# A change to a kernel

A Trainium2 kernel in raw Bass. Each change is traced through the code before it is run; then its result is given, and at the end why.

## The inputs

From the reference program:

~~~python
kernel_name = 'mk_gnn_ffn_d2_gnn_r32_990f7c'
~~~

The reference program's inputs, by name, type and shape:

~~~text
x: float32 [3125, 256]
src: int32 [53125]
dst: int32 [53125]
edge_weight: float32 [53125]
L0_gnn_W1: float32 [256, 1024]
L0_gnn_b1: float32 [1024]
L0_gnn_gamma: float32 [1024]
L0_gnn_beta: float32 [1024]
L0_gnn_W2: float32 [1024, 256]
L0_gnn_b2: float32 [256]
L0_ffn_router_w: float32 [8, 256]
L0_ffn_w1: float32 [8, 256, 256]
L0_ffn_b1: float32 [8, 256]
L0_ffn_w2: float32 [8, 256, 256]
L0_ffn_b2: float32 [8, 256]
L1_gnn_W: float32 [256, 512]
L1_gnn_b: float32 [256]
L1_ffn_gate_w: float32 [256, 16]
L1_ffn_gate_b: float32 [16]
L1_ffn_w1: float32 [16, 256, 512]
L1_ffn_b1: float32 [16, 512]
L1_ffn_w2: float32 [16, 512, 256]
L1_ffn_b2: float32 [16, 256]
L1_ffn_gamma: float32 [256]
L1_ffn_beta: float32 [256]
~~~

## The kernel

This version passes the check below. Parts that the changes do not touch are left out, as marked.

~~~python
import concourse.bass as bass
from concourse import mybir
from contextlib import ExitStack
fp32 = mybir.dt.float32
fp16 = mybir.dt.float16
i32 = mybir.dt.int32
u32 = mybir.dt.uint32
ALU = mybir.AluOpType
ACT = mybir.ActivationFunctionType
AX = mybir.AxisListType
ds = bass.ds
N = 3125
D = 256
NE = 53125
P = 125
T = N // P
DC = D // 128
# ... lines 18 to 21 left out
GROUP = 6
# ... lines 23 to 27 left out
REGION = -(-N // 128) * 128 + 128
# ... lines 29 to 35 left out
GROUP_TILES = 8
# ... lines 37 to 43 left out
def gnn_moe(nc, x, src, dst, edge_weight, L0_gnn_W1, L0_gnn_b1, L0_gnn_gamma, L0_gnn_beta, L0_gnn_W2,
            L0_gnn_b2, L0_ffn_router_w, L0_ffn_w1, L0_ffn_b1, L0_ffn_w2, L0_ffn_b2, L1_gnn_W, L1_gnn_b,
            L1_ffn_gate_w, L1_ffn_gate_b, L1_ffn_w1, L1_ffn_b1, L1_ffn_w2, L1_ffn_b2, L1_ffn_gamma,
            L1_ffn_beta, out):
# ... lines 48 to 54 stand in the diff
            return ctx.enter_context(nc.sbuf_tensor(name, shape, dt))
        stage_sems = []
        stage = [0]
        def sem(name):
            s = nc.alloc_semaphore(f"{name}_{stage[0]}")
            stage_sems.append(s)
            return s
# ... lines 62 to 66 left out
        def dram(name, shape, dt=fp32):
            return nc.dram_tensor(name, shape, dt, kind="Internal").ap()
        src_pad = dram("src_pad", [NE_LEN], i32)
        dst_pad = dram("dst_pad", [NE_LEN], i32)
        ew_pad = dram("ew_pad", [NE_LEN])
        xn16_dram = dram("xn16_dram", [N, 2 * D], fp16)
        xn_dram = dram("xn_dram", [N, D])
        rec_dram = dram("rec_dram", [NE + 128, 3])
# ... lines 75 to 87 stand in the diff
                size *= d
            flat = t[0:parts, at:at + size // 2].bitcast(fp16) if half else t[0:parts, at:at + size]
            names = "abcd"[:len(dims)]
            if len(dims) == 1:
                return flat
            return flat.rearrange(f"p ({' '.join(names)}) -> p {' '.join(names)}",
                                  **{n: d for n, d in zip(names, dims)})
        h1T = view(arena, 0, [HC, N])
        ROWS = HC * N
# ... lines 97 to 118 left out
        gb_bc = view(work, 2304, [D])
        wT = view(arena, 16384 + T * D, [2 * DC, D])
        wraw = view(arena, ROWS, [DC, 2 * D])
        ident = sb("ident", [128, 128])
        ones = sb("ones", [128, 128])
        before = sb("before", [P, P])
        node_row = sb("node_row", [128, P])
        node_base = sb("node_base", [128, T])
# ... lines 127 to 137 stand in the diff
        pad_z = view(arena, 5376, [179], 25)
        shared = sb("shared", [128, 4 * D])
        meta_src = view(shared, 0, [U, KS]).bitcast(i32)
        meta_dst = view(shared, U * KS, [U, KS]).bitcast(i32)
# ... lines 142 to 150 left out
        y_out = view(shared, 0, [2, 2, D])
        fbet_bc = view(shared, 0, [D])
        scal = sb("scal", [1, 4])
        starts = sb("starts", [1, T], i32)
        rounds = sb("rounds", [1, 3], i32)
        degree = sb("degree", [P, T])
        rdegree = sb("rdegree", [P, T])
        mean_v = sb("mean_v", [P, T])
        mv = sb("mv", [P, T, 2])
        st6 = sb("st6", [P, T, 6])
        rstd = sb("rstd", [P, T])
        bnmv = sb("bnmv", [128, HC, 2])
        bn_scale = sb("bn_scale", [128, HC])
        bn_shift = sb("bn_shift", [128, HC])
        VROWS = 3 * HC + E0 * F0 // 128 + E1 * F1 // 128
        vec_rows = view(arena, 4352, [128], VROWS)
        vecs = sb("vecs", [128, VROWS])
# ... lines 168 to 174 left out
        psum = [ctx.enter_context(nc.psum_tensor(f"bank{i}", [128, 512], fp32)) for i in range(8)]
        s_x = [sem(f"s_x{b}") for b in range(T // U)]; s_w = sem("s_w"); s_const = sem("s_const"); s_pad = sem("s_pad")
# ... lines 177 to 185 left out
            def link(ins):
                n[0] += 1
                ins.then_inc(s, 1)
                eng.wait_ge(s, n[0])
# ... lines 190 to 219 left out
        with nc.Block() as block:
# ... lines 221 to 280 left out
            def _(pool):
# ... lines 282 to 288 left out
                pool.iota(expert_row[:, :], [[1, 16]], base=0, channel_multiplier=0,
                          allow_small_or_imprecise_dtypes=True).then_inc(s_const, 1)
                pool.iota(iota_sub, [[1, NSUB + 1]], base=0, channel_multiplier=0,
                          allow_small_or_imprecise_dtypes=True).then_inc(s_const, 1)
# ... lines 293 to 296 left out
                pool.affine_select(out=ident[:, :], in_=ident[:, :], compare_op=ALU.not_equal, fill=1.0,
                                   base=0, pattern=[[-1, 128]], channel_multiplier=1).then_inc(s_const, 1)
                pool.iota(kilo, [[1024, P]], base=0, channel_multiplier=0,
                          allow_small_or_imprecise_dtypes=True).then_inc(s_const, 1)
                pool.memset(before[:, :], 1.0).then_inc(s_const, 1)
                pool.iota(iota16, [[1, 128]], base=0, channel_multiplier=0,
                          allow_small_or_imprecise_dtypes=True).then_inc(s_const, 1)
                pool.iota(node_row[:, :], [[1, P]], base=0, channel_multiplier=0,
                          allow_small_or_imprecise_dtypes=True).then_inc(s_const, 1)
                pool.iota(node_base[:, :], [[P, T]], base=0, channel_multiplier=0,
                          allow_small_or_imprecise_dtypes=True).then_inc(s_const, 1)
                pool.iota(region_row[:, :], [[REGION, 16]], base=0, channel_multiplier=0,
                          allow_small_or_imprecise_dtypes=True).then_inc(s_const, 1)
# ... lines 310 to 315 stand in the diff
                pool.affine_select(out=before[:, :], in_=before[:, :], compare_op=ALU.is_gt, fill=0.0,
                                   base=0, pattern=[[1, P]], channel_multiplier=-1).then_inc(s_const, 1)
                pool.wait_ge(s_col, 1)
                pool.wait_ge(s_recd, 32)
                for b in range(T // U):
                    nc.gpsimd.indirect_dma_start(
                        out=lists[:, b, :], out_offset=None, in_=rec_dram[:, :],
                        in_offset=bass.IndirectOffsetOnAxis(ap=first_i[:, b:b + 1], axis=0)).then_inc(s_list, 16)
                for b in range(T // U):
# ... lines 325 to 327 left out
                    for t in range(b * U, (b + 1) * U):
                        pool.wait_ge(s_hi, t + 1)
                        pool.tensor_tensor(x16[:, t, D:2 * D], tok[:, t, :], x16[:, t, 0:D], ALU.subtract).then_inc(s_lo, 1)
# ... lines 331 to 443 left out
        def first_graph_dense():
            DW = [t for t in range(T) if t % U not in (1, 3)]
            GW = [t for t in range(T) if t % U in (1, 3)]
            ND, NG = len(DW), len(GW)
            GROUP = 3
            KG = KS // GROUP
            SLOTS = 4
            CUT = (0, 4, 8, 12, 16, 19, 22, T)
            PARTS = len(CUT) - 1
# ... lines 453 to 466 left out
            def place(g):
# ... lines 468 to 701 left out
        def first_graph_general():
            GROUP = 3
# ... lines 704 to 847 left out
        def second_graph_dense():
            DW = [t for t in range(T) if t % U in (1, 3)]
            GW = [t for t in range(T) if t % U not in (1, 3)]
            ND, NG = len(DW), len(GW)
            GROUP = 3
# ... lines 853 to 856 left out
            PARTS = len(CUT) - 1
# ... lines 858 to 887 left out
            with nc.Block() as block:
# ... lines 889 to 1027 left out
                def _(act):
# ... lines 1029 to 1047 left out
                    def copies(n):
# ... lines 1049 to 1052 left out
                        for c in range(DC):
                            scaled = nc.scalar.activation(turned[n % 2][:, DC + c, :], psum[4][:, (DC + c) * P:(DC + c + 1) * P], ACT.Copy,
                                                          scale=g_col[:, c:c + 1])
# ... lines 1056 to 1075 left out
        def second_graph_general():
# ... lines 1077 to 1089 left out
            with nc.Block() as block:
# ... lines 1091 to 1115 left out
                def _(pool):
                    def body(r, g, t, w, rb):
                        pool.wait_ge(s_meta[w], (rb + 1) * META)
                        pool.sem_inc(s_went_pool, 1)
                        for j in range(KS):
# ... lines 1121 to 1123 left out
                            nc.gpsimd.indirect_dma_start(
                                out=rows[:, j, :], out_offset=None, in_=xn_dram[:, :],
                                in_offset=bass.IndirectOffsetOnAxis(ap=meta_src[:, w, j:j + 1], axis=0)).then_inc(s_row[j], 16)
# ... lines 1127 to 1192 left out
                def _(act):
# ... lines 1194 to 1199 left out
                    def body(r, g, t, w, rb):
# ... lines 1201 to 1204 left out
                        for c in range(DC):
                            scaled = nc.scalar.activation(hT[:, DC + c, :], psum[2][:, (DC + c) * P:(DC + c + 1) * P], ACT.Copy,
                                                          scale=g_col[:, c:c + 1])
                        scaled.then_inc(s_ht, 1)
                    windows(act, body, first_source)
        def dispatch(layer, E, F, w1, w2, softmax_first):
            NT = moe_tiles(E)
            FC = F // 128
            B = T // U
            first = layer == 0
# ... lines 1215 to 1228 left out
            idf = small([T, 2]); sel = small([T, 2, E]); both = small([T, E]); rank = small([T, E])
            picked = small([T, 2, E]); posf = small([T, E]); place = small([T, 2])
            cum = small([T + 1, E]); cf = small([E]); ci = small([E], dt=i32); padded = small([E])
# ... lines 1232 to 1238 stand in the diff
            s_y = sem("s_y"); s_ycopy = sem("s_ycopy"); s_x = sem("s_x"); s_st = sem("s_st"); s_var = sem("s_var")
# ... lines 1240 to 1246 stand in the diff
                    if first:
                        sp.dma_start(w2g, L0_gnn_W2.rearrange("(m p) d -> p m d", p=128)).then_inc(s_w2, 16)
                        sp.dma_start(b2g_bc, L0_gnn_b2.partition_broadcast(128)).then_inc(s_w2, 16)
                        sp.dma_start(xres[:, :, :], x.rearrange("(t p) d -> p t d", p=P)).then_inc(s_xl, 16)
# ... lines 1251 to 1255 left out
                        sp.dma_start(w2s[:, e * FC * D:(e + 1) * FC * D].rearrange("p (c d) -> p c d", c=FC),
                                     w2[e].rearrange("(c p) d -> p c d", p=128)).then_inc(s_wl, 16)
# ... lines 1258 to 1273 stand in the diff
                        for m in range(HC):
                            part = h1T[:, m, b * U * P:(b + 1) * U * P]
                            nc.scalar.activation(part, part, ACT.Relu, bias=bn_shift[:, m:m + 1],
                                                 scale=bn_scale[:, m:m + 1]).then_inc(s_norm, 1)
# ... lines 1278 to 1307 left out
                    act.wait_ge(s_shift, 1)
                    nc.scalar.activation(ex[:, :, 0:n], ex[:, :, 0:n], ACT.Exp).then_inc(s_ex, 1)
# ... lines 1310 to 1323 stand in the diff
                    def product(t):
                        if t >= 2:
# ... lines 1326 to 1353 left out
                    def ranks(b):
# ... lines 1355 to 1357 left out
                        to = psum[6 + b % 2][0:P, 0:U * E]
# ... lines 1359 to 1385 left out
                def _(dve):
# ... lines 1387 to 1400 left out
                    def normalise(b):
# ... lines 1402 to 1404 left out
                        for t in range(b * U, (b + 1) * U):
                            nc.vector.tensor_scalar(tok[:, t, :], xres[:, t, :], mv[:, t, 0:1], rstd[:, t:t + 1],
                                                    ALU.subtract, ALU.mult).then_inc(s_tok, 1)
                    def choose(b):
# ... lines 1409 to 1413 left out
                        else:
                            nc.vector.tensor_tensor(lg[:, r, :], pt, over(gateb_bc[0:P, 0:E], U), ALU.add).then_inc(s_lgr, 1)
# ... lines 1416 to 1418 left out
                        for n, t in enumerate(range(b * U, (b + 1) * U)):
                            dve.wait_ge(s_top, 2 * b * U + n + 1)
# ... lines 1421 to 1426 stand in the diff
                        dve.wait_ge(s_both, b + 1)
                        for t in range(b * U, (b + 1) * U):
                            nc.vector.tensor_tensor(cum[:, t + 1, :], cum[:, t, :], both[:, t, :], ALU.add).then_inc(s_cum, 1)
                            dve.wait_ge(s_cum, t + 1)
                    def places(b):
                        r = slice(b * U, (b + 1) * U)
                        dve.wait_ge(s_rank, b + 1)
                        nc.vector.tensor_copy(rank[:, r, :], psum[6 + b % 2][0:P, 0:U * E].rearrange("p (t e) -> p t e", e=E)).then_inc(s_rkr, 1)
# ... lines 1435 to 1439 left out
                        nc.vector.tensor_copy(pos_in[:, r, :], place[:, r, :]).then_inc(s_pos, 1)
                    if first:
# ... lines 1442 to 1444 left out
                        scale = chain(dve, s_bn)
# ... lines 1446 to 1494 left out
                    nc.vector.tensor_tensor(ex[:, :, 0:n], v8[:, :, 0:n], v8[:, :, 0:1].broadcast_to([P, T, n]), ALU.subtract).then_inc(s_shift, 1)
                    q = padded
                    s = 1
                    while s < E:
                        to = ends[s.bit_length() % 2]
                        nc.vector.tensor_copy(to[:, 0:s], q[:, 0:s]).then_inc(s_own, 1)
                        link.count[0] += 1
                        link(nc.vector.tensor_tensor(to[:, s:E], q[:, s:E], q[:, 0:E - s], ALU.add))
                        q = to
                        s *= 2
                    link(nc.vector.tensor_tensor(base, q, padded, ALU.subtract))
                    link(nc.vector.tensor_scalar(filled, q[0:1, E - 1:E], float((GROUP_TILES - 1 - tail_tiles(E)) * 128), None, ALU.add))
# ... lines 1507 to 1522 stand in the diff
                    link(nc.vector.tensor_tensor(tcmp, tcmp, over(adj, NT, 1), ALU.mult))
# ... lines 1524 to 1530 stand in the diff
                        link(nc.vector.reciprocal(zs, zs))
                        link(nc.vector.tensor_tensor(ex[:, :, 0:2], ex[:, :, 0:2], zs.unsqueeze(2).broadcast_to([P, T, 2]), ALU.mult))
# ... lines 1533 to 1537 left out
                    link(nc.vector.tensor_tensor(picked, sel, wts[:, :, :].unsqueeze(3).broadcast_to([P, T, 2, E]), ALU.mult))
                    link(nc.vector.tensor_tensor(comb, picked[:, :, 0, :], picked[:, :, 1, :], ALU.add))
        def experts_stage(layer, E, F, w1, w2, act_fn):
            NT = moe_tiles(E)
# ... lines 1542 to 1561 stand in the diff
                        experts = []
                        if engine is not None:
                            _, words = nc.values_load_multi_w_load_instructions(
                                tile_word[0:1, ds(i * (G // 4), count // 4)], engines=(engine,), min_val=0, max_val=(1 << 16) - 1)
                            experts = [eng.snap((words[w // 4] >> 4 * (w % 4)) & (E - 1)) for w in range(count)]
                        body(i, experts, count, more)
                    n = eng.value_load(tile_groups[0:1, 0:1], min_val=1, max_val=(NT - TAIL) // G)
                    with eng.Fori(0, n) as i:
                        step(i, G, True)
                    step(n, TAIL, False)
# ... lines 1572 to 1578 stand in the diff
                    if layer == 1:
                        sp.dma_start(fbet_bc, L1_ffn_beta.partition_broadcast(128)).then_inc(s_gb, 16)
                        sp.dma_start(fgam_bc[:, :], L1_ffn_gamma.partition_broadcast(128)).then_inc(s_gb, 16)
                    for e in range(early, E):
                        sp.dma_start(w2s[:, e * FC * D:(e + 1) * FC * D].rearrange("p (c d) -> p c d", c=FC),
                                     w2[e].rearrange("(c p) d -> p c d", p=128)).then_inc(s_w2l, 16)
                    def body(i, experts, count, more):
                        for w in range(count):
# ... lines 1587 to 1592 stand in the diff
                    if layer == 1:
                        sp.wait_ge(s_gb, 32)
                @block.tensor
                def _(pe):
                    def x_transposes(i, w):
                        pe.wait_ge(s_xi[w % S], (i * (G // S) + w // S + 1) * 16)
                        for c in range(DC):
# ... lines 1600 to 1605 stand in the diff
                    for w in range(S):
                        x_transposes(0, w)
                    def body(i, experts, count, more):
                        def first_product(w):
                            pe.wait_ge(s_xc, i * (G // 2) + w // 2 + 1)
                            pe.wait_ge(s_gc, i * G + w + 1)
# ... lines 1612 to 1615 left out
                        def hidden_transposes(w):
                            pe.wait_ge(s_hc, i * G + w + 1)
# ... lines 1618 to 1620 left out
                        def second_product(w):
                            pe.wait_ge(s_gc, S + i * G + w + 1)
                            pe.wait_ge(s_oc, i * (G // 2) + w // 2 + 1)
# ... lines 1624 to 1631 left out
                        for w in range(count):
                            if w + 2 < count:
                                first_product(w + 2)
                            if w + 1 < count:
# ... lines 1636 to 1641 stand in the diff
                                x_transposes(i, w + S + 1)
                    groups(pe, body, mybir.EngineType.PE)
                @block.scalar
                def _(act):
                    act.sem_inc(s_gc, S)
                    def body(i, experts, count, more):
                        if act_fn is ACT.Gelu:
                            nc.scalar.activation(scal[:, 0:1], eps[0:1, :], act_fn).then_inc(s_table, 1)
                            act.wait_ge(s_table, i + 1)
                        for w in range(count):
                            act.wait_ge(s_g, 2 + i * G + w + 1)
                            act.wait_ge(s_o2, i * G + w + 1)
# ... lines 1654 to 1659 left out
                def _(dve):
                    dve.sem_inc(s_oc, 2)
# ... lines 1662 to 1669 stand in the diff
                    for w in range(0, S, 2):
                        xT_copy(0, w)
                    def body(i, experts, count, more):
                        def hidden_copy(w):
                            dve.wait_ge(s_h, S + i * G + w + 1)
                            dve.wait_ge(s_g, i * G + w + 1)
# ... lines 1676 to 1682 stand in the diff
                        for w in range(count):
                            if w + 2 < count:
# ... lines 1685 to 1687 left out
                            elif more or w + S < count:
                                xT_copy(i, w + S)
# ... lines 1690 to 1748 stand in the diff
                        pe.wait_ge(s_v, 32)
                        for i in range(2 * DC):
# ... lines 1751 to 1754 left out
                    pe.wait_ge(s_b2, 16)
                    def first_rows(t):
                        pe.wait_ge(s_part, t + 1)
                        nc.tensor.matmul(psum[2 + t % 4][0:P, 0:D], ident[0:P, 0:P], part[:, t % 4, :], start=False, stop=True).then_inc(s_first, 1)
                    for t in range(T):
                        if t >= 2:
                            pe.wait_ge(s_cc, t - 1)
                        nc.tensor.transpose(psum[t % 2][0:E, 0:P], comb[:, t, :], ident[0:P, 0:P]).then_inc(s_ct, 1)
# ... lines 1763 to 1771 stand in the diff
                            first_rows(t - 1)
# ... lines 1773 to 1788 stand in the diff
                                             bias=eps[0:P, :]).then_inc(s_sq, 1)
                    for t in range(T):
                        weighted(t)
                        if t - 1 in BATCH[1:]:
                            roots(BATCH.index(t - 1) - 1)
                    roots(B - 1)
# ... lines 1795 to 1804 stand in the diff
                        dve.wait_ge(s_c, t + 1)
                        nc.vector.bn_stats(st6[:, t, :], result[:, t, :]).then_inc(s_st, 1)
# ... lines 1807 to 1809 left out
                        nc.vector.bn_aggr(mv[:, t, :], st6[:, t, :]).then_inc(s_var, 1)
                    def reciprocals(b):
                        dve.wait_ge(s_sq, b + 1)
                        nc.vector.reciprocal(rstd[:, BATCH[b]:BATCH[b + 1]], mean_v[:, BATCH[b]:BATCH[b + 1]]).then_inc(s_rs, 1)
                        dve.wait_ge(s_rs, b + 1)
                    def normalise(t, step):
                        if first and step == 0:
                            nc.vector.tensor_scalar(tok[:, t, :], xres[:, t, :], mv[:, t, 0:1], rstd[:, t:t + 1],
                                                    ALU.subtract, ALU.mult).then_inc(s_n, 1)
# ... lines 1819 to 1843 left out
                    for t in range(done, T + 1):
                        if t < T:
# ... lines 1846 to 1857 stand in the diff
                return view(arena, 27304, [E * DC * F]), view(arena, 0, [E * (F // 128) * D]), 0
            return view(arena, 0, [E * DC * F]), view(arena, E * DC * F, [E * (F // 128) * D]), 10
# ... lines 1860 to 1898 left out
~~~

## The check

Each version is built for the chip and then run in the instruction-level simulator with its race detector on. The run must end, and the outputs must be finite and agree with the reference within bounds. A version can fail by a data race, a semaphore race, a deadlock, NaN or inf, wrong values, a read of memory that it has not written, or a refusal by the build. The simulator fills memory that was never written with NaN and refuses most reads of bytes that still belong to an earlier tile.

## Change 1, to the kernel above

~~~diff
--- before.py
+++ after.py
@@ -48,7 +48,6 @@
     E0, E1 = L0_ffn_w1.shape[0], L1_ffn_w1.shape[0]
     F0, F1 = L0_ffn_w1.shape[2], L1_ffn_w1.shape[2]
     MOST_TILES = max(moe_tiles(E0), moe_tiles(E1))
-    SLOTS = 128 * MOST_TILES
     ctx = ExitStack()
     with ctx:
         def sb(name, shape, dt=fp32):
@@ -75,13 +74,14 @@
         ewl_dram = dram("ewl_dram", [128, NSUB])
         rowl_dram = dram("rowl_dram", [128, NSUB + 1], fp16)
         coll_dram = dram("coll_dram", [128, NSUB + 1], fp16)
-        slots_in = dram("slots_in", [max(E0, E1) * REGION, D])
-        slots_out = dram("slots_out", [SLOTS, D])
+        slots_in = dram("slots_in", [max(E0, E1) * REGION + 128, D + 2])
+        y_dram = dram("y_dram", [2 * N + 128, D])
         xres_t = sb("xres", [P, T, D + 1])
         xres = xres_t[:, :, 0:D]
-        tok = sb("tok", [P, T, D])
+        tok_t = sb("tok", [P, T, D + 2])
+        tok = tok_t[:, :, 0:D]
         arena = sb("arena", [128, 32768])
-        work = sb("work", [128, 4096])
+        work = sb("work", [128, 4104])
         def view(t, at, dims, parts=128, half=False):
             size = 1
             for d in dims:
@@ -127,11 +127,11 @@
         expert_row = sb("expert_row", [128, 16])
         region_row = sb("region_row", [128, 16])
         nibble_row = sb("nibble_row", [1, MOST_TILES])
-        zero_rows = sb("zero_rows", [128, D])
+        zero_rows = sb("zero_rows", [128, D + 2])
         comb_all = sb("comb_all", [128, T * 16])
         row_hot = [view(t, 0, [4, 128], half=True) for t in (zero_rows, comb_all)]
         iota16 = view(comb_all, 256, [128], half=True)
-        fgam_bc = zero_rows
+        fgam_bc = zero_rows[:, 0:D]
         tile_start = sb("tile_start", [1, MOST_TILES])
         eps = sb("eps", [128, 1])
         pad_i = view(arena, 5120, [179], 25).bitcast(i32)
@@ -310,6 +310,8 @@
                 pool.iota(tile_start[:, :], [[128, MOST_TILES]], base=0, channel_multiplier=0,
                           allow_small_or_imprecise_dtypes=True).then_inc(s_const, 1)
                 pool.memset(degree[:, :], 0.0).then_inc(s_const, 1)
+                pool.iota(tok_t[:, :, D], [[2 * P, T]], base=0, channel_multiplier=2,
+                          allow_small_or_imprecise_dtypes=True)
                 for k in range(4):
                     pool.memset(nibble_row.rearrange("p (n k) -> p n k", k=4)[:, :, k], float(16 ** k)).then_inc(s_const, 1)
                 pool.wait_ge(s_const, 13)
@@ -1232,7 +1234,7 @@
             ends = [small([E]), small([E])]; base = small([E]); adj = small([E], 1)
             tcmp = small([NT, E], 1); tcount = small([NT], 1); valid = small([NT], 1)
             nibble = small([NT], 1); word = small([NT // 4], 1); filled = small([1], 1)
-            wts, pos, pos_in, comb, tile_word, tile_row, pad_row = routing(E)
+            wts, pos_in, comb, tile_word, tile_row, pad_row = routing(E)
             def over(a, n=T, p=P):
                 return a.unsqueeze(1).broadcast_to([p, n, E])
             s_w2 = sem("s_w2"); s_wl = sem("s_wl"); s_bn = sem("s_bn"); s_bns = sem("s_bns"); s_norm = sem("s_norm")
@@ -1240,7 +1242,7 @@
             s_sq = sem("s_sq"); s_rs = sem("s_rs"); s_tok = sem("s_tok"); s_lt = sem("s_lt"); s_lc = sem("s_lc")
             s_lg = sem("s_lg"); s_lgr = sem("s_lgr"); s_both = sem("s_both"); s_rank = sem("s_rank"); s_rkr = sem("s_rkr")
             s_pos = sem("s_pos"); s_total = sem("s_total"); s_own = sem("s_own"); s_top = sem("s_top"); s_shift = sem("s_shift")
-            s_ex = sem("s_ex"); s_sc = sem("s_sc"); s_pad = sem("s_pad"); s_padrow = sem("s_padrow"); s_cum = sem("s_cum"); s_xl = sem("s_xl"); s_zero = sem("s_zero"); s_zeros = sem("s_zeros")
+            s_ex = sem("s_ex"); s_sc = sem("s_sc"); s_pad = sem("s_pad"); s_padrow = sem("s_padrow"); s_cum = sem("s_cum"); s_xl = sem("s_xl"); s_zero = sem("s_zero")
             with nc.Block() as block:
                 @block.sync
                 def _(sp):
@@ -1258,16 +1260,13 @@
                     sp.wait_ge(s_wl, 16 * (E + early))
                     if first:
                         sp.wait_ge(s_xl, 16)
-                        sp.wait_ge(s_zero, 1)
-                        behind = 2 * N // 128 * 128
-                        sp.dma_start(slots_out[behind:SLOTS, :].rearrange("(n p) d -> p n d", p=128),
-                                     zero_rows[:, :].unsqueeze(1).broadcast_to([128, (SLOTS - behind) // 128, D])).then_inc(s_zeros, 16)
-                        sp.wait_ge(s_zeros, 16)
+                        sp.wait_ge(s_zero, 3)
                     sp.wait_ge(s_padrow, 1)
                     for e in range(E):
                         row = sp.value_load(pad_row[0:1, e:e + 1], min_val=e * REGION, max_val=e * REGION + N)
                         sp.dma_start(slots_in[ds(row, 128), :], zero_rows[:, :]).then_inc(s_pad, 16)
-                    sp.wait_ge(s_pad, 16 * E)
+                    sp.dma_start(slots_in[E * REGION:E * REGION + 128, :], zero_rows[:, :]).then_inc(s_pad, 16)
+                    sp.wait_ge(s_pad, 16 * (E + 1))
                 @block.scalar
                 def _(act):
                     def batch_norm(b):
@@ -1310,14 +1309,17 @@
                 @block.gpsimd
                 def _(pool):
                     if first:
-                        pool.memset(zero_rows[:, :], 0.0).then_inc(s_zero, 1)
+                        pool.memset(zero_rows[:, 0:D], 0.0).then_inc(s_zero, 1)
+                        pool.iota(zero_rows[:, D:D + 1], [[0, 1]], base=2 * N, channel_multiplier=1,
+                                  allow_small_or_imprecise_dtypes=True).then_inc(s_zero, 1)
+                        pool.memset(zero_rows[:, D + 1:D + 2], -1.0).then_inc(s_zero, 1)
                     for t in range(T):
                         if t % U == 0:
                             pool.wait_ge(s_pos, t // U + 1)
                         for k in range(2):
                             nc.gpsimd.indirect_dma_start(
                                 out=slots_in[:, :], out_offset=bass.IndirectOffsetOnAxis(ap=pos_in[:, t, k:k + 1], axis=0),
-                                in_=tok[:, t, :], in_offset=None).then_inc(s_sc, 16)
+                                in_=tok_t[:, t, :], in_offset=None).then_inc(s_sc, 16)
                     pool.wait_ge(s_sc, 16 * 2 * T)
                 @block.tensor
                 def _(pe):
@@ -1421,6 +1423,7 @@
                             nc.vector.max_index(i8[:, t, :], v8[:, t, :], lg[:, t, :]).then_inc(s_top, 1)
                         dve.wait_ge(s_top, 2 * (b + 1) * U)
                         link(nc.vector.tensor_copy(idf[:, r, :], i8[:, r, 0:2]))
+                        nc.vector.tensor_copy(tok_t[:, r, D + 1], idf[:, r, 1])
                         link(nc.vector.tensor_tensor(sel[:, r, :, :], expert_row[0:P, 0:E].unsqueeze(1).unsqueeze(1).broadcast_to([P, U, 2, E]),
                                                      idf[:, r, :].unsqueeze(3).broadcast_to([P, U, 2, E]), ALU.is_equal))
                         nc.vector.tensor_tensor(both[:, r, :], sel[:, r, 0, :], sel[:, r, 1, :], ALU.add).then_inc(s_both, 1)
@@ -1507,16 +1510,12 @@
                     link(nc.vector.tensor_copy(tile_groups[:, :], filled))
                     link(nc.vector.tensor_scalar(tile_groups[:, :], tile_groups[:, :], 7 + GROUP_TILES.bit_length() - 1, 0,
                                                  ALU.logical_shift_right, ALU.logical_shift_left))
-                    link(nc.vector.tensor_tensor(posf, rank, over(base), ALU.add))
-                    link(nc.vector.tensor_tensor(picked, sel, posf.unsqueeze(2).broadcast_to([P, T, 2, E]), ALU.mult))
-                    link(nc.vector.tensor_reduce(place, picked, AX.X, ALU.add))
-                    link(nc.vector.tensor_copy(pos[:, :, :], place))
                     link(nc.vector.tensor_tensor(adj, region_row[0:1, 0:E], base[0:1, :], ALU.subtract))
                     link(nc.vector.tensor_tensor(tcmp, over(q[0:1, :], NT, 1),
                                                  tile_start[:, 0:NT].unsqueeze(2).broadcast_to([1, NT, E]), ALU.is_le))
                     link(nc.vector.tensor_reduce(tcount, tcmp, AX.X, ALU.add))
-                    link(nc.vector.tensor_scalar(nibble, tcount, float(E - 1), None, ALU.min))
-                    link(nc.vector.tensor_tensor(nibble, nibble, nibble_row[:, 0:NT], ALU.mult))
+                    link(nc.vector.tensor_scalar(tile_e[:, 0:NT], tcount, float(E - 1), None, ALU.min))
+                    link(nc.vector.tensor_tensor(nibble, tile_e[:, 0:NT], nibble_row[:, 0:NT], ALU.mult))
                     link(nc.vector.tensor_reduce(word, nibble.rearrange("p (n k) -> p n k", k=4), AX.X, ALU.add))
                     link(nc.vector.tensor_copy(tile_word[:, 0:NT // 4], word))
                     link(nc.vector.tensor_tensor(tcmp, over(expert_row[0:1, 0:E], NT, 1), tcount.unsqueeze(2).broadcast_to([1, NT, E]), ALU.is_equal))
@@ -1524,7 +1523,8 @@
                     link(nc.vector.tensor_scalar(valid, tcount, float(E), None, ALU.is_lt))
                     link(nc.vector.tensor_reduce(tcount, tcmp, AX.X, ALU.add))
                     link(nc.vector.tensor_tensor(tcount, tcount, tile_start[:, 0:NT], ALU.add))
-                    link(nc.vector.tensor_tensor(tile_row[:, 0:NT], tcount, valid, ALU.mult))
+                    link(nc.vector.scalar_tensor_tensor(tcount, tcount, -float(E * REGION), valid, ALU.add, ALU.mult))
+                    link(nc.vector.tensor_scalar(tile_row[:, 0:NT], tcount, float(E * REGION), None, ALU.add))
                     dve.wait_ge(s_ex, 1)
                     if softmax_first:
                         link(nc.vector.tensor_reduce(zs, ex, AX.X, ALU.add))
@@ -1542,20 +1542,20 @@
             FC = F // 128
             eb = EB0 if layer == 0 else EB1
             w1s, w2s, early = expert_weights(layer, E, F)
-            _, _, _, _, tile_word, tile_row, _ = routing(E)
+            _, _, _, tile_word, tile_row, _ = routing(E)
             G = GROUP_TILES
             TAIL = tail_tiles(E)
             S = 4
             assert G % S == 0 and TAIL % S == 0
-            xin = view(work, 0, [S, D])
-            xT = view(work, 1024, [S, D])
-            hN = view(work, 2048, [2, 512])
-            hTt = view(work, 3072, [2, 512])
+            xin = view(work, 0, [S, D + 2])
+            xT = view(work, S * (D + 2), [S, D])
+            hN = view(work, 2056, [2, 512])
+            hTt = view(work, 3080, [2, 512])
             s_xi = [sem(f"s_xi_{w}") for w in range(S)]
             s_yo = [sem(f"s_yo_{q}") for q in range(2)]
             s_xt = sem("s_xt"); s_xc = sem("s_xc"); s_h = sem("s_h"); s_hc = sem("s_hc")
             s_g = sem("s_g"); s_gc = sem("s_gc"); s_o2 = sem("s_o2"); s_oc = sem("s_oc")
-            s_gb = sem("s_gb"); s_table = sem("s_table"); s_w2l = sem("s_w2l"); s_went = sem("s_went"); s_stored = sem("s_stored")
+            s_gb = sem("s_gb"); s_te = sem("s_te"); s_ix = sem("s_ix"); s_table = sem("s_table"); s_w2l = sem("s_w2l"); s_went = sem("s_went"); s_stored = sem("s_stored")
             with nc.Block() as block:
                 def groups(eng, body, engine=None):
                     def step(i, count, more):
@@ -1572,7 +1572,7 @@
                 @block.sync
                 def _(sp):
                     def load(n, slot):
-                        row = sp.value_load(tile_row[0:1, ds(n, 1)], min_val=0, max_val=E * REGION - 128)
+                        row = sp.value_load(tile_row[0:1, ds(n, 1)], min_val=0, max_val=E * REGION)
                         sp.dma_start(xin[:, slot, :], slots_in[ds(row, 128), :]).then_inc(s_xi[slot], 16)
                     for w in range(S):
                         load(w, w)
@@ -1587,6 +1587,8 @@
                             if more or w + S < count:
                                 sp.wait_ge(s_xt, i * G + w + 1)
                                 sp.sem_inc(s_went, 1)
+                                sp.wait_ge(s_ix, i * (G // 2) + w // 2 + 1)
+                                sp.sem_inc(s_went, 1)
                                 load(i * G + w + S, w % S)
                     groups(sp, body)
                     sp.wait_ge(s_w2l, 16 * (E - early))
@@ -1600,6 +1602,7 @@
                             at = (w % 2) * D + c * 128
                             last = nc.tensor.transpose(psum[4 + w % S // 2][:, at:at + 128], xin[:, w % S, c * 128:(c + 1) * 128], ident[:, :])
                         last.then_inc(s_xt, 1)
+                    nc.tensor.matmul(psum[7][:, 0:NT], ones[0:1, 0:128], tile_e[:, 0:NT], start=True, stop=True).then_inc(s_te, 1)
                     pe.sem_inc(s_h, S)
                     pe.sem_inc(s_g, 2)
                     pe.sem_inc(s_o2, 2)
@@ -1636,6 +1639,7 @@
                                 hidden_transposes(w + 1)
                             if w == 0:
                                 pe.wait_ge(s_w2l, 16 * (E - early))
+                                pe.wait_ge(s_te, 2)
                             second_product(w)
                             if w % 2 == 0 and (more or w + S < count):
                                 x_transposes(i, w + S)
@@ -1662,8 +1666,17 @@
                     if layer == 1:
                         dve.wait_ge(s_gb, 32)
                         nc.vector.tensor_tensor(xres[:, :, :], xres[:, :, :], fbet_bc[0:P, :].unsqueeze(1).broadcast_to([P, T, D]), ALU.add)
+                    dve.wait_ge(s_te, 1)
+                    nc.vector.tensor_copy(tile_e_bc[:, 0:NT], psum[7][:, 0:NT]).then_inc(s_te, 1)
+                    dve.wait_ge(s_te, 2)
                     def xT_copy(i, w):
                         dve.wait_ge(s_xt, i * G + w + 2)
+                        dve.wait_ge(s_stored, i * (G // 2) + w // 2 + 1)
+                        for v in (w, w + 1):
+                            last = nc.vector.scalar_tensor_tensor(y_row[:, v % G:v % G + 1], xin[:, v % S, D + 1:D + 2],
+                                                                  tile_e_bc[:, ds(i * G + v, 1)], xin[:, v % S, D:D + 1],
+                                                                  ALU.is_equal, ALU.add)
+                        last.then_inc(s_ix, 1)
                         dve.wait_ge(s_h, i * G + w + 2)
                         nc.vector.tensor_copy(xT[:, w % S:w % S + 2, :],
                                               psum[4 + w % S // 2][:, :].rearrange("p (w d) -> p w d", w=2)).then_inc(s_xc, 1)
@@ -1676,7 +1689,7 @@
                             nc.vector.tensor_copy(hN[:, w % 2, 0:F], psum[w % S][:, 0:F]).then_inc(s_hc, 1)
                         def result_copy(q):
                             dve.wait_ge(s_o2, 2 + i * G + 2 * q + 2)
-                            dve.wait_ge(s_stored, i * (G // 2) + q + 1)
+                            dve.wait_ge(s_stored, 2 + i * (G // 2) + q + 1)
                             nc.vector.tensor_copy(y_out[:, q % 2, :, :], psum[6 + q % 2][:, :].rearrange("p (w d) -> p w d", w=2)).then_inc(s_oc, 1)
                         hidden_copy(0)
                         hidden_copy(1)
@@ -1690,59 +1703,58 @@
                     groups(dve, body)
                 @block.gpsimd
                 def _(pool):
-                    pool.sem_inc(s_stored, 2)
+                    pool.sem_inc(s_stored, 4)
                     def body(i, experts, count, more):
                         for q in range(count // 2):
                             pool.wait_ge(s_oc, 2 + i * (G // 2) + q + 1)
                             pool.sem_inc(s_went, 1)
-                            pool.dma_start(slots_out[ds((i * (G // 2) + q) * 256, 256), :].rearrange("(w p) d -> p w d", w=2),
-                                           y_out[:, q % 2, :, :]).then_inc(s_yo[q % 2], 16)
+                            for w in range(2):
+                                nc.gpsimd.indirect_dma_start(
+                                    out=y_dram[:, :], out_offset=bass.IndirectOffsetOnAxis(ap=y_row[:, 2 * q + w:2 * q + w + 1], axis=0),
+                                    in_=y_out[:, q % 2, w, :], in_offset=None).then_inc(s_yo[q % 2], 16)
                             if q:
-                                pool.wait_ge(s_yo[(q - 1) % 2], (i * (G // 4) + (q - 1) // 2 + 1) * 16)
+                                pool.wait_ge(s_yo[(q - 1) % 2], (i * (G // 4) + (q - 1) // 2 + 1) * 32)
                                 pool.sem_inc(s_stored, 1)
-                        pool.wait_ge(s_yo[1], (i * (G // 4) + count // 4) * 16)
+                        pool.wait_ge(s_yo[1], (i * (G // 4) + count // 4) * 32)
                         pool.sem_inc(s_stored, 1)
                     groups(pool, body)
         def combine(layer, E, NT, b2):
-            NQ = 10
             BATCH = [0, 5, 10, 15, 20, 23, T]
             B = len(BATCH) - 1
+            LOAD = [0, 2, 6, 12, 18, T]
             first = layer == 0
-            ygath = view(arena, 0, [NQ, D], P)
-            part = view(arena, NQ * D, [4, D], P)
+            y_in = view(arena, 0, [T, 2 * D], P)
+            part = view(arena, T * 2 * D, [4, D], P)
             b2e = view(work, 0, [D], E)
             combT = view(work, D, [4, P], 16)
-            wts, pos, _, comb, _, _, _ = routing(E)
-            s_b2 = sem("s_b2"); s_yg = [sem(f"s_yg{n}") for n in range(NQ)]
+            wts, _, comb, _, _, _ = routing(E)
+            s_b2 = sem("s_b2"); s_yg = [sem(f"s_yg{n}") for n in range(len(LOAD) - 1)]; s_both = sem("s_both")
             s_ct = sem("s_ct"); s_cc = sem("s_cc"); s_bb = sem("s_bb"); s_part = sem("s_part"); s_first = sem("s_first"); s_c = sem("s_c")
             s_st = sem("s_st"); s_var = sem("s_var"); s_sq = sem("s_sq"); s_rs = sem("s_rs")
             s_n = sem("s_n"); s_gain = sem("s_gain"); s_io = sem("s_io")
             s_v = sem("s_v"); s_vt = sem("s_vt"); s_vd = sem("s_vd")
             result = xres if first else tok
+            def loaded(eng, t):
+                if t in LOAD:
+                    eng.wait_ge(s_yg[LOAD.index(t)], 32)
             with nc.Block() as block:
                 @block.sync
                 def _(sp):
-                    sp.dma_start(b2e, b2).then_inc(s_b2, 16)
-                    if first:
-                        sp.dma_start(wraw, L1_gnn_W.rearrange("(o p) i -> p o i", p=128)).then_inc(s_v, 16)
-                        sp.dma_start(gb_bc, L1_gnn_b.partition_broadcast(128)).then_inc(s_v, 16)
-                        sp.wait_ge(s_v, 32)
-                    sp.wait_ge(s_b2, 16)
+                    y_rows = y_dram[0:2 * N, :].rearrange("(t p k) d -> p t (k d)", p=P, k=2)
+                    for b in range(len(LOAD) - 1):
+                        for p0, p1 in ((0, 112), (112, P)):
+                            sp.dma_start(y_in[p0:p1, LOAD[b]:LOAD[b + 1], :], y_rows[p0:p1, LOAD[b]:LOAD[b + 1], :]).then_inc(s_yg[b], 16)
                     to = (xn_dram if first else out).rearrange("(t p) d -> p t d", p=P)
                     for b in range(B):
                         sp.wait_ge(s_n, BATCH[b + 1])
-                        sp.dma_start(to[:, BATCH[b]:BATCH[b + 1], :], tok[:, BATCH[b]:BATCH[b + 1], :]).then_inc(s_io, 16)
-                    sp.wait_ge(s_io, 16 * B)
+                        for p0, p1 in ((0, 112), (112, P)):
+                            sp.dma_start(to[p0:p1, BATCH[b]:BATCH[b + 1], :], tok[p0:p1, BATCH[b]:BATCH[b + 1], :]).then_inc(s_io, 16)
+                    sp.wait_ge(s_io, 32 * B)
                 @block.gpsimd
                 def _(pool):
-                    for t in range(T):
-                        for k in range(2):
-                            n = 2 * t + k
-                            if n >= NQ:
-                                pool.wait_ge(s_c if k else s_part, t - NQ // 2 + 1)
-                            nc.gpsimd.indirect_dma_start(
-                                out=ygath[:, n % NQ, :], out_offset=None, in_=slots_out[0:NT * 128, :],
-                                in_offset=bass.IndirectOffsetOnAxis(ap=pos[:, t, k:k + 1], axis=0)).then_inc(s_yg[n % NQ], 16)
+                    if first:
+                        for t in range(T):
+                            pool.tensor_tensor(xres[:, t, :], xres[:, t, :], tok[:, t, :], ALU.add).then_inc(s_both, 1)
                 @block.tensor
                 def _(pe):
                     if first:
@@ -1763,9 +1775,9 @@
                         if t >= 4:
                             pe.wait_ge(s_c, t - 3)
                         to = psum[2 + t % 4][0:P, 0:D]
-                        nc.tensor.matmul(to, ident[0:P, 0:P], tok[:, t, :], start=True, stop=False)
                         if first:
-                            nc.tensor.matmul(to, ident[0:P, 0:P], xres[:, t, :], start=False, stop=False)
+                            pe.wait_ge(s_both, t + 1)
+                        nc.tensor.matmul(to, ident[0:P, 0:P], xres[:, t, :] if first else tok[:, t, :], start=True, stop=False)
                         pe.wait_ge(s_cc, t + 1)
                         nc.tensor.matmul(to, combT[0:E, t % 4, :], b2e, start=False, stop=False).then_inc(s_bb, 1)
                         if t:
@@ -1773,16 +1785,19 @@
                     first_rows(T - 1)
                 @block.scalar
                 def _(act):
+                    act.dma_start(b2e, b2).then_inc(s_b2, 16)
+                    if first:
+                        act.dma_start(wraw, L1_gnn_W.rearrange("(o p) i -> p o i", p=128)).then_inc(s_v, 16)
+                        act.dma_start(gb_bc, L1_gnn_b.partition_broadcast(128)).then_inc(s_v, 16)
                     def weighted(t):
                         act.wait_ge(s_ct, t + 1)
                         if t >= 4:
                             act.wait_ge(s_bb, t - 3)
                         nc.scalar.copy(combT[0:E, t % 4, :], psum[t % 2][0:E, 0:P]).then_inc(s_cc, 1)
-                        n = 2 * t
-                        act.wait_ge(s_yg[n % NQ], 16 * (n // NQ + 1))
+                        loaded(act, t)
                         if t >= 4:
                             act.wait_ge(s_first, t - 3)
-                        nc.scalar.activation(part[:, t % 4, :], ygath[:, n % NQ, :], ACT.Copy, scale=wts[:, t, 0:1]).then_inc(s_part, 1)
+                        nc.scalar.activation(part[:, t % 4, :], y_in[:, t, 0:D], ACT.Copy, scale=wts[:, t, 0:1]).then_inc(s_part, 1)
                     def roots(b):
                         act.wait_ge(s_var, BATCH[b + 1])
                         nc.scalar.activation(mean_v[:, BATCH[b]:BATCH[b + 1]], mv[:, BATCH[b]:BATCH[b + 1], 1], ACT.Sqrt,
@@ -1795,10 +1810,9 @@
                 @block.vector
                 def _(dve):
                     def add_rows(t, other):
-                        n = 2 * t + 1
-                        dve.wait_ge(s_yg[n % NQ], 16 * (n // NQ + 1))
+                        loaded(dve, t)
                         dve.wait_ge(s_first, t + 1)
-                        nc.vector.scalar_tensor_tensor(result[:, t, :], ygath[:, n % NQ, :], wts[:, t, 1:2], psum[2 + t % 4][0:P, 0:D],
+                        nc.vector.scalar_tensor_tensor(result[:, t, :], y_in[:, t, D:2 * D], wts[:, t, 1:2], psum[2 + t % 4][0:P, 0:D],
                                                        ALU.mult, ALU.add).then_inc(s_c, 1)
                         if other is not None:
                             normalise(other, 0)
@@ -1846,12 +1860,14 @@
                             normalise(t, 0)
                         if t > done:
                             normalise(t - 1, 1)
-        wts_all = sb("wts", [P, T, 2]); pos_all = sb("pos", [P, T, 2], i32); pos_in_all = sb("pos_in", [P, T, 2], i32)
+        wts_all = sb("wts", [P, T, 2]); pos_in_all = sb("pos_in", [P, T, 2], i32)
         tile_word_all = sb("tile_word", [1, MOST_TILES // 4], i32); tile_row_all = sb("tile_row", [1, MOST_TILES], i32)
         tile_groups = sb("tile_groups", [1, 1], i32)
         pad_row_all = sb("pad_row", [1, 16], i32)
+        tile_e = sb("tile_e", [1, MOST_TILES]); tile_e_bc = sb("tile_e_bc", [128, MOST_TILES])
+        y_row = sb("y_row", [128, GROUP_TILES], i32)
         def routing(E):
-            return (wts_all, pos_all, pos_in_all, comb_all[0:P, 0:T * E].rearrange("p (t e) -> p t e", e=E),
+            return (wts_all, pos_in_all, comb_all[0:P, 0:T * E].rearrange("p (t e) -> p t e", e=E),
                     tile_word_all, tile_row_all, pad_row_all)
         def expert_weights(layer, E, F):
             if layer == 0:
~~~

### Trace

1. The diff in order.
 - `slots_out` and `SLOTS` go. `slots_in` gains 128 rows and 2 columns. `y_dram` [2N+128, D] is new. `tok` becomes a 256-column view of `tok_t` (258 wide). `work` grows to 4104.
 - `zero_rows` is 258 wide and `fgam_bc` is its first 256 columns.
 - Pool iota fills `tok_t[:, :, D]`.
 - Dispatch: `s_zero` counts 3, one more pad DMA goes to row E*REGION, the scatter carries 258 columns, DVE copies the second choice into column D+1, the `pos` chain goes, `tile_e` is kept, and `tile_row` of idle tiles becomes E*REGION.
 - Experts: `work` views move, PE broadcasts `tile_e` through `psum[7]`, DVE computes `y_row` (`s_ix`), and Pool scatters into `y_dram`.
 - Combine: linear loads into `y_in`, `s_yg` 10→5, Pool adds tok to xres (`s_both`), and weight loads move to the act queue.

2. Row tags. The iota gives 2p + 250t = 2(125t + p), at most 6248, exact in fp32. It has no increment, but its column is read only by the dispatch scatter, in a later Block; the printed Pool reads of `tok` in its own Block stay inside 0:D. `tok_t[:, r, D + 1]` copies `idf[:, r, 1]` after a link on `idf`. The scatter waits `s_pos`, which DVE raises later; the Trainium skill states that VectorE's queue is strict FIFO, so the copy precedes that increment.

3. Are pads tagged? `zero_rows` has D = 2N+p and D+1 = -1, and SP waits `s_zero` 3, so all three Pool writes are covered. Layer 1 reuses them; `row_hot` and `fgam_bc` touch only words 0..255. The last pad DMA ends at E*REGION+128, the exact extent of `slots_in` for the larger E. REGION is 25·128+128 = 3328, and an expert's pad ends at most at 3125+128 = 3253, inside its region.

4. `tile_row`: (tcount − E·REGION)·valid + E·REGION gives the real row, or E·REGION when invalid. The `max_val` was raised to E*REGION, and `ds(row,128)` stays in bounds. `tile_e` is written before `tcount` is reused. `posf` and `place` are still fed in `places`.

5. `psum[7]`: PE writes it at the start with `s_te` 1. DVE waits 1, copies, reaches 2, and waits 2 itself. PE waits 2 before its first `second_product`, which is what writes banks 6 and 7. The `x_transposes` between use banks 4 and 5. Wait ≥1 can be met only by PE, since DVE's increment follows it. The operands are `ones[0:1, 0:128]` and `tile_e[0:1, NT]`: K=1, legal.

6. `work`: xin 0..1032, xT 1032..2056, hN 2056..3080, hTt 3080..4104. This fits exactly.

7. `y_row` reuse. Pair j overwrites the columns of pair j−4 and waits `s_stored` ≥ j+1. With the seed of 4, that means pair j−4 has been stored. The first trip needs 1 and has 4; j=4 needs 5, one real store. `result_copy` waits 2+q+1, so pair q−2 is stored, as the old seed of 2 gave.
 Can this deadlock? `xT_copy(i, w + S)` at current pair c needs pair c−2 stored. Pool announces c−2 after issuing c−1 (or at body end), so `result_copy(c-1)` must come first. The lines between `if w + 2 < count:` and the `elif` are left out; the `elif` form fits result copies at odd w and xT copies at even w, which puts c−1 first. No cycle is seen.

8. xin reuse: SP now also waits `s_ix` ≥ i·4 + w//2 + 1, which is the call that read tile w's tags. Those reads follow `s_xt`, which follows the load. For w=0, i=0 this is 1, from the prelude. Closed by that wait.

9. The index: (second choice == tile_e) + 2n gives 2n+1 exactly when the tile belongs to the second choice. −1 never matches, so pads land at 2N+p ≤ 2N+127. The int32 output is converted on write. Pool reads `y_row` after `s_oc`, later on the DVE FIFO than the `y_row` write. `y_row` has 8 columns and Pool uses `2 * q + w` up to count−1, so TAIL must be at most 8; `tail_tiles` is left out.

10. `s_yo`: two DMAs of 16 per pair, and waits scaled to 32. Pair q+2 on the same semaphore is issued only after q was waited for, so no later DMA fills the count. The last pair of a body is waited for too.

11. Do scatters overlap in DRAM? Real rows are unique: each (token, choice) occupies one slot. Idle tiles all write 2N..2N+127, and the two DMAs of one pair are not separated by a wait, so two idle tiles write the same spare rows unordered. The Trainium skill says nothing orders DMAs across the engines. The values are never read: combine reads `y_dram[0:2 * N, :]`. Whether the detector marks it depends on how it resolves indirect rows. The passing code keeps many scatters and pad DMAs open on `slots_in`, so whole-tensor conflicts are not charged, but those real rows were disjoint. This remains open, as a real overlap on scratch rows.

12. Combine space: y_in takes 25·512 = 12800 words and part ends at 13824. wT starts at 16384+6400 = 22784. wraw starts at HC·3125. The 27304 of layer 0's w1 equals 25000+2048+256, which fits HC=8 with w2g and b2g, so wraw starts at 25000. No overlap.

13. Combine order: `s_yg[b]` gets two 16s; act and DVE each wait 32 at t in 0, 2, 6, 12, 18. The row mapping (t p k) gives 2(125t+p)+k, matching the tags. Every row below 2N was written. PE waits `s_both` t+1 before reading xres[t]; DVE overwrites xres[t] only after `s_first` t+1, and tok[t] after that, so Pool's reads precede. SP's removed waits on `s_b2` and `s_v` still have PE's waits on both.

14. Space: the large tensors (arena 131072, work 16416, xres 25700, tok 25800, shared 4096) make 203084 bytes, and the printed small ones bring it to roughly 210000, against about 212992. Net growth is some hundreds of bytes (tok +200, pos −200, tile_e twice, y_row). The total cannot be formed because allocations are left out, so a small refusal risk stays.

15. Weighing: counts, tags and reuse waits agree on all printed trips. The riskiest new accesses are the `y_row` columns, closed by `dve.wait_ge(s_stored, ...)` with the seed of 4, and the spare-row overlap, which touches no byte that is read. The forecast is a pass, with a data race on the spare rows as the main alternative.

Verdict before the run: it passes the check (chance of passing: 66 in 100).

### Result

The version failed with a data race.

~~~text
RaceCondition: Single-core race (core 0)
WRITE(y_dram) without proper synchronization with prior op WRITE(y_dram) that updates s_yo_0_4 to 448, but this WRITE only waited on s_yo_0_4 >= 416 since its last clear or decrement (296 increments before that are not counted). Both are SDMA packets (numbered per (queue, engine) ring, over the whole run, in the order their producers registered them): prior is packet #288 on SWDGE queue 0 (qPoolDynamic) engine 7; current is packet #289 on SWDGE queue 0 (qPoolDynamic) engine 0: different SDMA engines of one queue, and nothing but a waited semaphore orders packets across engines. Remedy: wait th [cut]
Prior Instruction I-10235 :  PL DMACopy out=[dt.float32@y_dram_set:[[256, 6378], [1, 256]]] in=[dt.float32@shared_set+256:[[1024, 128], [1, 256]], dt.int32@y_row_set+5:[[8, 128], [1, 1]], R[Pool_last_index_10233]] queue=qPoolDynamic mode=Copy oob_is_err=True cce_op=AluOpType.bypass single_packet=False ant_dge_precooked=False  update:S[s_yo_0_4]+=16
Current Instruction I-10244 :  PL DMACopy out=[dt.float32@y_dram_set:[[256, 6378], [1, 256]]] in=[dt.float32@shared_set+512:[[1024, 128], [1, 256]], dt.int32@y_row_set+6:[[8, 128], [1, 1]], R[Pool_last_index_10242]] queue=qPoolDynamic mode=Copy oob_is_err=True cce_op=AluOpType.bypass single_packet=False ant_dge_precooked=False  update:S[s_yo_1_4]+=16
~~~

## Trying a fix

Step 11 found it. Spare rows from 2N recur in pads and idle tiles. The prior write used `y_row` column 5 and raised `s_yo_0_4` to 448; the current one used column 6 after waiting only for 416. Neighbouring pairs overlap too, so with the spare rows shared every scatter gets its own wait here. The remedy text is cut.

~~~diff
--- before.py
+++ after.py
@@ -1713,9 +1713,6 @@
                                     out=y_dram[:, :], out_offset=bass.IndirectOffsetOnAxis(ap=y_row[:, 2 * q + w:2 * q + w + 1], axis=0),
                                     in_=y_out[:, q % 2, w, :], in_offset=None).then_inc(s_yo[q % 2], 16)
-                            if q:
-                                pool.wait_ge(s_yo[(q - 1) % 2], (i * (G // 4) + (q - 1) // 2 + 1) * 32)
-                                pool.sem_inc(s_stored, 1)
-                        pool.wait_ge(s_yo[1], (i * (G // 4) + count // 4) * 32)
-                        pool.sem_inc(s_stored, 1)
+                                pool.wait_ge(s_yo[q % 2], (i * (G // 4) + q // 2) * 32 + 16 * (w + 1))
+                                pool.sem_inc(s_stored if w else s_went, 1)
                     groups(pool, body)
         def combine(layer, E, NT, b2):
~~~

Each scatter into `y_dram` is now issued only after the previous one has landed, both inside a pair and across pairs. The counts reach 32 per pair, and `s_stored` still rises once per pair, no later than before, so no new cycle of waits arises. The scatters lose their overlap. A fault hidden in the second layer or in combine, or a left-out use of `s_went`, remains the main risk. Chance of passing: 81 in 100.

The patched version passed the check.

The pass confirms that unordered scatters into `y_dram` were the fault; the version was not run on a chip. Waiting on `s_yo` after each scatter cures it but over-orders: scatters to disjoint real rows now wait for each other too, and the overlap within and between pairs is given up. The other place to mend is the shared spare block, `base=2 * N` with `y_dram` enlarged, so that tiles in flight get distinct spare rows.

## Why change 1 failed

What decides the case is, as the message puts it, that "nothing but a waited semaphore orders packets across engines"; the Trainium skill's DMA page agrees. Before the change, each pair went to its own `slots_out` range, so a wait one pair behind left only disjoint writes open.

On a chip the order is equally open, but combine reads only `y_dram[0:2 * N, :]`, and real rows are unique, so no used byte is harmed (not run).

The trace in hindsight. Step 11 found the overlap, "two idle tiles write the same spare rows unordered", noted that "The values are never read", and left it open. Step 15 weighed it as an alternative. That the values are never read concerns the result, while the check also fails on a race itself.

Step 11 was also too narrow: it considered only "the two DMAs of one pair". Step 10's check that the last pair is waited for is right, but `if q: pool.wait_ge(s_yo[(q - 1) % 2], ...)` left pair q open while q+1 was issued. The patched version waits after each scatter, which closes both windows. Step 11 also named only idle tiles. In step 9's "pads land at 2N+p", p is the row within `zero_rows`, and the pad DMA puts row 0 at an expert's first unused slot, so the pads of every partial tile start at 2N and can collide too.

To carry over. When linear stores become scatters with padding sent to spare rows, check that those rows are distinct across every DMA in flight together, including the pair the wait leaves open, or that a waited semaphore orders the DMAs that share them; the detector objects even if nobody reads them.
